# A change to a kernel

A Trainium2 kernel in raw Bass. Each change is traced through the code before it is run; then its result is given, and at the end why.

## The inputs

The reference program's inputs, by name, type and shape:

~~~text
x: float32 [1250, 768]
src: int32 [21250]
dst: int32 [21250]
edge_weight1: float32 [21250, 1]
L0_gnn_W_ah: float32 [768, 768]
L0_gnn_b_ah: float32 [768]
L0_gnn_W0: float32 [768, 768]
L0_gnn_a_src0: float32 [4, 192]
L0_gnn_a_dst0: float32 [4, 192]
L0_gnn_b0: float32 [768]
L0_gnn_W1: float32 [768, 768]
L0_gnn_a_src1: float32 [4, 192]
L0_gnn_a_dst1: float32 [4, 192]
L0_gnn_b1: float32 [768]
L0_gnn_W2: float32 [768, 768]
L0_gnn_a_src2: float32 [4, 192]
L0_gnn_a_dst2: float32 [4, 192]
L0_gnn_b2: float32 [768]
L0_gnn_W_out: float32 [2304, 768]
L0_gnn_b_out: float32 [768]
L0_mix_w_qkv: float32 [2304, 768]
L0_mix_w_proj: float32 [768, 768]
L0_mix_b_proj: float32 [768]
L0_mix_proj_mat: float32 [256, 64]
L0_ffn_switch_w: float32 [768, 8]
L0_ffn_switch_b: float32 [8]
L0_ffn_w1: float32 [8, 768, 384]
L0_ffn_b1: float32 [8, 384]
L0_ffn_w2: float32 [8, 384, 768]
L0_ffn_b2: float32 [8, 768]
~~~

## The kernel

This version passes the check below. Parts that the changes do not touch are left out, as marked.

~~~python
import itertools
from contextlib import ExitStack
import concourse.bass as bass
from concourse import mybir
ALU = mybir.AluOpType
ACT = mybir.ActivationFunctionType
AX = mybir.AxisListType
F32 = mybir.dt.float32
BF16 = mybir.dt.bfloat16
I32 = mybir.dt.int32
U32 = mybir.dt.uint32
U16 = mybir.dt.uint16
N, D, E = 1250, 768, 21250
P = 128
NT = -(-N // P)
# ... lines 16 to 29 left out
EXPERTS, F = 8, 384
# ... lines 31 to 33 left out
EP = 125
# ... lines 35 to 57 left out
PARTS = ((0, 105), (105, 195))
WIDEST = PARTS[0][1]
SLOT_TILES = 2 * EXPERTS
NOWHERE = 4096.0
COUNT_RATE, FIRST_EDGE_RATE, EDGE_RATE, ATTENTION_RATE = 0.6, 1.1, 0.6, 0.5
def rows(t):
    return min(P, N - t * P)
def at(t):
    return slice(t * P, t * P + rows(t))
# ... lines 67 to 275 left out
def row_block(block):
# ... lines 277 to 290 left out
    def one(name):
        return lambda i: [(name, 2 * NT * block + i)]
    yield from in_step([(7, store), (0, load), (4, whole(*(("row_turn",) if block else ("row_turn", "x_in2")))),
                        (6, whole(*(() if block else ("x_bias",)))), (6, one("row_mm")), (5, whole("row_split")),
                        (7, one("row_add"))], 2 * NT, ticks=2)
# ... lines 296 to 300 left out
def last_order():
    u0 = NT * LAYERS
    def one(name):
        return lambda t: [(name, t)]
    def loads(t):
        yield "row_in", u0 + t
        if t in (2, 5, 8):
            yield "w1_in", t // 3
            yield "w2_in", t // 3
            yield "b2_in", t // 3
    def new_x(t):
        yield "row_mm", 2 * (u0 + t) + 1
        yield "row_add", 2 * (u0 + t) + 1
        yield "new_x", t
        yield "new_norm", t
        yield "rows_out", t
    def choose(t):
        yield "logits", t
# ... lines 319 to 326 stand in the diff
    for j in range(4):
        yield "slots_in", j
        yield "own", next(own)
    for e in range(EXPERTS + 1):
        if e < EXPERTS:
            for j in range(2 * e, 2 * e + 2):
                yield "slots_turn", j
                if j + 4 < SLOT_TILES:
                    yield "slots_in", j + 4
                for t in itertools.islice(own, 3):
                    yield "own", t
            yield "hidden", e
            if e == 0:
                for i in range(3, WEIGHT_SETS):
                    yield "w1_in", i
                    yield "w2_in", i
# ... lines 343 to 346 left out
        if e:
            yield "expert_out", e - 1
            if e - 1 + WEIGHT_SETS < EXPERTS:
                yield "w2_in", e - 1 + WEIGHT_SETS
            if e - 1 + 3 < EXPERTS:
                yield "b2_in", e - 1 + 3
# ... lines 353 to 360 left out
        self.engine, self.signals, self.passed = engine, signals, {}
    def wait_ge(self, name, value):
        if self.passed.get(name, 0) < value:
            self.engine.wait_ge(self.signals[name], TAKEN_OVER[name][1] + value if name in TAKEN_OVER else value)
            self.passed[name] = value
SIGNALS = """
set_up pool_set keys edge_cols_in bias_col_in x_in0 x_in1 table_zero same_key placed scatter0 scatter1 ln_stat ln_root
xn_ready turned turned_hi turned_lo w_in0 w_in1 w_in2 w_hi w_lo a_in0 a_in1 wa_sum x1_mm x1_relu x1_hi x1_lo h_set
h_mm h_hi asd_in h_out0 h_out1 h_out2 as_turned as_row as_rows_out as_low_in feats_zero feats_in feats_hi feats_lo
v_set v_mm v_copy v_out0 v_out1 qk_mm qk_square qk_hi qk_lo norm_mm diag_in qk_out0 qk_out1 top_mm k_max top_v top_pe
# ... lines 371 to 377 stand in the diff
""".split()
TAKEN_OVER = {
    "shift_in0": ("x_in0", 80), "shift_in1": ("x_in1", 80),
    "bg_in0": ("a_in0", 64), "bg_in1": ("bias_col_in", 16), "v_in0": ("edge_cols_in", 32),
# ... lines 382 to 393 left out
def program(nc, x, src_rows, dst_rows, src_cols, dst_cols, W_ah, b_ah, Wg, a_src, a_dst, bg, W_out, b_out,
            wT_qkv, wT_proj, b_proj, projT, switch_w, switch_b, w1, b1_cols, w2, b2, out):
    ctx = ExitStack()
    with ctx:
        T, V, A, G = nc.tensor, nc.vector, nc.scalar, nc.gpsimd
        sem = {name: ctx.enter_context(nc.semaphore(name)) for name in SIGNALS}
        sem.update({name: sem[first] for name, (first, _) in TAKEN_OVER.items()})
        bank = [ctx.enter_context(nc.psum_tensor(f"bank{i}", [128, 512], F32)) for i in range(8)]
# ... lines 402 to 410 left out
        mixed_rows = dram("mixed_rows", (N, D))
# ... lines 412 to 414 left out
        base = 16512
        cursor = [base]
# ... lines 417 to 421 left out
        def put(name, shape, dt=F32):
            t = nc.alloc_sbuf_tensor_at(name, shape, dt, offset=cursor[0])
            cursor[0] += size(shape, dt)
            return t
# ... lines 426 to 428 left out
        r_spent = cursor[0]
# ... lines 430 to 434 left out
        over = cursor[0]
        count = put("count", [P, NT, N], U16)
        after_count = cursor[0]
        cursor[0] = over
        cols = [put(f"edge_cols{i}", [EP, CHUNKS], I32) for i in range(2)]
# ... lines 440 to 444 left out
        spare_i, spare = put("spare_i", [EP, 1], I32), put("spare", [EP, 1])
        assert cursor[0] <= after_count
        cursor[0] = over
        w1s, w2s = [put("w1_0", [128, KD, F])], [put("w2_0", [128, KF, D])]
        pm = put("pm", [P, 8, NT])
# ... lines 450 to 462 stand in the diff
        cursor[0] = at_logits
        iota_i = put("iota_i", [P, WIDEST], I32)
        r_a = cursor[0] = after_count
        xs = put("xs", [P, NT, D])
        r_b = cursor[0]
        cursor[0] = r_a
        x1T = [put(f"x1T_{p}", [128, KD, N], BF16) for p in ("hi", "lo")]
        assert cursor[0] <= r_b
        cursor[0] = r_a
        absent = put("absent", [P, NT, N], BF16)
        att1 = put("att1", [P, NT, 128])
        assert cursor[0] <= r_b
        cursor[0] = r_a
# ... lines 476 to 478 left out
        assert cursor[0] <= r_b
        cursor[0] = r_a
        sT_high = put("sT_high", [128, KD // 2, SLOTS])
        sr = [put(f"sr{i}", [P, D]) for i in range(3)]
        assert cursor[0] <= r_b
        cursor[0] = r_b
        wacc = put("wacc", [P, NT, D])
        x2 = wacc
        r_c = cursor[0]
        cursor[0] = r_b
        base_row = [put(f"base_row{i}", [P, D]) for i in range(4)]
        cursor[0] = r_b
        xnT = [put(f"xnT_{p}", [128, KD, N], BF16) for p in ("hi", "lo")]
        assert cursor[0] <= r_c
        cursor[0] = r_b
# ... lines 494 to 498 left out
        cursor[0] = r_b
# ... lines 500 to 503 left out
        cursor[0] = r_c
        wg = [[put(f"wg{i}_{p}", [128, KD, WIDE], BF16) for p in ("hi", "lo")] for i in range(2)]
        r_d = cursor[0]
        cursor[0] = r_c
# ... lines 508 to 512 left out
        cursor[0] = r_c
# ... lines 514 to 516 left out
        cursor[0] = r_c
# ... lines 518 to 522 left out
        cursor[0] = r_c
        xf = put("xf", [P, NT, D])
        mi = [put(f"mi{i}", [P, D]) for i in range(2)]
        assert cursor[0] <= r_d
        cursor[0] = r_c
# ... lines 528 to 530 left out
        cursor[0] = r_d
# ... lines 532 to 539 left out
        after = cursor[0]
        cursor[0] = r5
# ... lines 542 to 548 left out
        cursor[0] = r_d
        sT_low = put("sT_low", [128, KD // 2, SLOTS])
        after_features = cursor[0]
        cursor[0] = r_d
        w_o.insert(0, [put(f"w_o0_{p}", [128, KD, D], BF16) for p in ("hi", "lo")])
        assert cursor[0] <= after_features
        cursor[0] = r_d
        pr, ro = put("pr", [P, N]), put("ro", [P, N])
        mate, won = put("mate", [P, N], BF16), put("won", [P, N], BF16)
        even, win = put("even", [P, P], BF16), put("win", [P, P], BF16)
        cnt = put("cnt", [P, 3, NT])
# ... lines 560 to 568 stand in the diff
        qf = [put(f"qf{i}", [128, 2 * MT, P]) for i in range(4)]
        context = put("context", [128, MT, 2, HD + 1])
        q_max, q_shift = put("q_max", [P, NT, 2]), put("q_shift", [P, NT, 2])
        inv = put("inv", [P, 2, 2])
        assert cursor[0] <= after_features
        cursor[0] = after_features
        hb1 = put("hb1", [P, NT, HW])
        rb1 = [put(f"shift_b1{j}", [P, N]) for j in range(2)]
        assert cursor[0] <= r_e
        cursor[0] = r_e
        h_out = [put(f"h_row{i}", [P, GH, HW]) for i in range(3)]
        r_f = cursor[0]
        cursor[0] = r_e
        hb = [put("hb0", [P, NT, HW]), hb1]
        bgh = [put(f"bgh{i}", [P, GC]) for i in range(2)]
        assert cursor[0] <= r_f
        cursor[0] = after_features
        w1s.append(put("w1_1", [128, KD, F]))
        w2s.append(put("w2_1", [128, KF, D]))
# ... lines 588 to 590 left out
        assert cursor[0] <= r_f
        cursor[0] = r_f
        att = [put("att0", [P, NT, 128]), att1]
        cursor[0] = r_f
# ... lines 595 to 601 left out
        after = cursor[0]
        assert cursor[0] <= 229368
        cursor[0] = r_f
        as_row_sb = put("as_row", [8 * LAYERS, N])
        cursor[0] = r_f
        orow = [put(f"orow{i}", [128, D]) for i in range(2)]
        assert cursor[0] <= r_g
        cursor[0] = r_turned
        orow += [put(f"orow{i}", [128, D]) for i in (2, 3)]
        cursor[0] = r_g
        bo = put("bo", [P, D])
        cursor[0] = r_g
        w1s += [put("w1_2", [128, KD, F]), w1_3, w1_4]
        w2s += [put("w2_2", [128, KF, D]), w2_3, w2_4]
# ... lines 616 to 621 stand in the diff
        identP = ident[0:P, 0:P]
        half_bank = [b[:, :].bitcast(BF16) for b in bank]
        def ident_of(t):
            return ident[0:rows(t), 0:rows(t)]
        def by_tiles(d, t0, t1):
# ... lines 627 to 681 left out
        def tensor_program(engine):
# ... lines 683 to 791 left out
            def top_turn(_):
                pe.wait_ge("top_v", 1)
                T.transpose(bank[5][0:1, 0:P], top[0:P, 0:1], identP).then_inc(sem["top_pe"], 1)
# ... lines 795 to 863 left out
            def q_out(pair, b):
# ... lines 865 to 867 left out
                for u in range(2):
# ... lines 869 to 872 left out
                    for hh in range(2):
                        for m in range(MT):
                            ins = T.matmul(ov[0:R, u, hh, :], qf[q % 4][:, hh * MT + m, 0:R], context[:, m, hh, :],
                                           start=u == 0 and hh == 0 and m == 0, stop=m == MT - 1,
                                           skip_group_check=True)
# ... lines 878 to 904 left out
            def f_turn(t):
                R = rows(t)
                pe.wait_ge("acc_copied", 3 * 2 * LH)
                pe.wait_ge("xf_ready", t + 1)
                for g in range(2):
                    pe.wait_ge("f_hi", 2 * t + g - 1)
# ... lines 911 to 914 left out
            def logits(t):
                R = rows(t)
                pe.wait_ge("switch_in", 32)
                pe.wait_ge("f_hi", 2 * t + 2)
                pe.wait_ge("rank_rows", t)
                for k in range(KD):
                    ins = T.matmul(bank[2][0:R, 0:EXPERTS], fT[t % 2][:, k, 0:R], sw[:, k, :], start=k == 0,
                                   stop=k == KD - 1)
                ins.then_inc(sem["logit_mm"], 1)
            def rank_turn(t):
                R = rows(t)
                pe.wait_ge("route_v", ROUTE_STEPS * (t + 1))
                for a in range(2):
                    ins = T.transpose(bank[2][0:P, a * P:a * P + R], pm[0:R, 1 + a, t:t + 1].broadcast_to([R, P]),
                                      ident_of(t))
                ins.then_inc(sem["rank_turned"], 1)
            def beat_(t):
                R = rows(t)
                pe.wait_ge("ranks", 1 + RANK_STEPS * t + 2)
                pe.wait_ge("row_sum", 2 * NT * LAYERS)
                for u in range(t):
                    for a, beaten in enumerate((mate, won)):
                        ins = T.matmul(bank[7][0:P, u:u + 1], beaten[0:R, at(u)], signs[0:R, a:a + 1],
                                       start=t == 1 and a == 0, stop=t == NT - 1 and a == 1, skip_group_check=True)
# ... lines 939 to 951 stand in the diff
                for g in range(2):
                    pe.wait_ge("slots_lo" if g else "slots_hi", j)
                    for k in range(3):
                        kk = 3 * g + k
                        ins = T.transpose(bank[2 + g][:, k * n:(k + 1) * n],
                                          sr[j % 4][0:n, kk * 128:(kk + 1) * 128], ident[0:n, 0:n])
                    ins.then_inc(sem["slots_turned"], 1)
            def hidden(e):
# ... lines 960 to 962 left out
                for f in range(KF):
                    i = KF * e + f
                    pe.wait_ge("gelu", i - 1)
                    for k in range(KD):
                        ins = T.matmul(bank[i % 2][:, 0:CAP], w1s[e % WEIGHT_SETS][:, k, f * 128:(f + 1) * 128],
                                       sT_of(k)[:, e * CAP:(e + 1) * CAP], start=k == 0, stop=k == KD - 1)
                    ins.then_inc(sem["hid_mm"], 1)
            def expert_out(e):
                pe.wait_ge("gelu", KF * (e + 1))
                pe.wait_ge(f"w2_in{e % WEIGHT_SETS}", 16 * (e // WEIGHT_SETS + 1))
                for part, (r0, r1) in enumerate(PARTS):
# ... lines 974 to 980 left out
            mine = dict(keys_turn=keys_turn, turn=turn, x1=x1, h=h, as_rows=as_rows_, v=v, qk=qk, norms=norms, k_top=k_top, top_turn=top_turn, top_spread=top_spread,
                        count_turn=count_turn, gather=gather, dash=dash, k_sum=k_sum, q_turn=q_turn, q_out=q_out,
                        row_turn=row_turn, row_mm=row_mm, f_turn=f_turn, logits=logits,
                        rank_turn=rank_turn, beat=beat_, map=map_, slots_turn=slots_turn, hidden=hidden, expert_out=expert_out)
# ... lines 985 to 987 left out
        def vector_program(engine):
# ... lines 989 to 995 left out
            def keys(_):
                ve.wait_ge("edge_cols_in", 32)
                V.scalar_tensor_tensor(key_c[:, :], cols[0][:, :], float(N), cols[1][:, :], ALU.mult,
                                       ALU.add).then_inc(sem["keys"], 1)
                ve.wait_ge("pool_set", 5)
                V.tensor_copy(spare[:, :], spare_i[:, :]).then_inc(sem["keys"], 1)
            def ln_stats(b):
# ... lines 1003 to 1016 left out
                V.tensor_scalar(v, v, LN_EPS, None, ALU.add).then_inc(sem["ln_stat"], 1)
# ... lines 1018 to 1020 left out
                V.tensor_tensor(u, v, r, ALU.mult).then_inc(sem["ln_stat"], 1)
                ve.wait_ge("ln_stat", n + 3)
                V.tensor_tensor(u, u, r, ALU.mult).then_inc(sem["ln_stat"], 1)
                ve.wait_ge("ln_stat", n + 4)
                V.tensor_scalar(u, u, -0.5, 1.5, ALU.mult, ALU.add).then_inc(sem["ln_stat"], 1)
                ve.wait_ge("ln_stat", n + 5)
                V.tensor_tensor(r, r, u, ALU.mult).then_inc(sem["ln_stat"], 1)
            def norm(t):
# ... lines 1029 to 1031 left out
                V.tensor_scalar(xn[t % 2][0:R, :], xs[0:R, t, :], stats[0:R, t, 12:13], stats[0:R, t, 14:15],
                                ALU.subtract, ALU.mult).then_inc(sem["xn_ready"], 1)
            def turn(t):
                R = rows(t)
                for g in range(2):
# ... lines 1037 to 1040 left out
                    V.tensor_tensor(xnT[1][:, ks, at(t)], ps, xnT[0][:, ks, at(t)],
                                    ALU.subtract).then_inc(sem["turned_lo"], 1)
            def w_split(j):
                buf, parts = w_views(j)
                ve.wait_ge("w_hi", j + 1)
                V.tensor_tensor(parts[1], buf, parts[0], ALU.subtract).then_inc(sem["w_lo"], 1)
# ... lines 1047 to 1069 left out
            def x1(n):
# ... lines 1071 to 1073 left out
                V.tensor_tensor(x1T[1][:, m, c0:c1], x1f[n % 2][:, 0:c1 - c0], x1T[0][:, m, c0:c1],
                                ALU.subtract).then_inc(sem["x1_lo"], 1)
# ... lines 1076 to 1086 left out
            def as_rows_(_):
                for t in range(NT):
                    R = rows(t)
                    ve.wait_ge("as_turned", t + 1)
                    V.tensor_copy(as_row_sb[:, at(t)], bank[6 + t % 2][0:8 * LAYERS, 0:R]).then_inc(sem["as_row"], 1)
                ve.wait_ge("asd_in", NT * LAYERS)
                for l in range(LAYERS):
                    V.tensor_scalar(as_low[:, :, 4 * l:4 * l + 4], asd[:, :, 8 * l:8 * l + 4], SLOPE - 1.0, None,
                                    ALU.mult).then_inc(sem["as_low_in"], 1)
# ... lines 1096 to 1130 left out
            def norms(m):
                n = m // NC
                which, pair = 1 - n % 2, n // 2
# ... lines 1134 to 1151 left out
            def top_spread(_):
# ... lines 1153 to 1156 left out
                V.tensor_scalar(k_shift[:, :, :], diag[:, 1, :, :], top[0:P, 2:3], -1.0, ALU.add,
                                ALU.mult).then_inc(sem["top_v"], 1)
            def count_(t):
# ... lines 1160 to 1162 left out
                V.tensor_tensor(count[:, t, :], tb[0][:, :], tb[1][:, :], ALU.add).then_inc(sem["counted"], 1)
                ve.wait_ge("counted", 2 * t + 1)
                V.tensor_tensor(count[0:R, t, at(t)], count[0:R, t, at(t)], ident_of(t),
                                ALU.add).then_inc(sem["counted"], 1)
# ... lines 1167 to 1186 left out
            def shifts(l):
# ... lines 1188 to 1192 left out
                V.tensor_tensor(mz[:, :, :], m_col[:, ls, :].rearrange("p h t -> p t h"), ad,
                                ALU.add).then_inc(sem["shift_v"], 1)
# ... lines 1195 to 1199 left out
                V.tensor_tensor(shift[:, :, 0:GH], ad, ms[:, :, :], ALU.subtract).then_inc(sem["shift_v"], 1)
                V.scalar_tensor_tensor(shift[:, :, GH:2 * GH], ad, SLOPE, ms[:, :, :], ALU.mult,
                                       ALU.subtract).then_inc(sem["shift_v"], 1)
# ... lines 1203 to 1221 left out
            def weigh(i):
# ... lines 1223 to 1226 left out
                V.scalar_tensor_tensor(e, e, 1.0, count[:, 2 * pair:2 * pair + 2, ns], ALU.min,
                                       ALU.mult).then_inc(sem["edge_w"], 1)
# ... lines 1229 to 1240 left out
            def q_exp(pair, t):
# ... lines 1242 to 1252 left out
                V.scalar_tensor_tensor(q_shift[0:R, t, :], q_max[0:R, t, :], -1.0, diag[0:R, 0, t, 2 * pair:2 * pair + 2],
                                       ALU.mult, ALU.subtract).then_inc(sem["q_max"], 1)
# ... lines 1255 to 1263 left out
            def out_split(jj):
                ve.wait_ge("out_hi", jj + 1)
                V.tensor_tensor(w_o[jj // KD % 2][1][:, jj % KD, :], st2[jj % 2][:, :],
                                w_o[jj // KD % 2][0][:, jj % KD, :], ALU.subtract).then_inc(sem["out_lo"], 1)
            def x_bias(u):
# ... lines 1269 to 1271 left out
                V.tensor_tensor(xr[u % 2][0:R, :], xr[u % 2][0:R, :], bp[0:R, :], ALU.add).then_inc(sem["x_biased"], 1)
            def row_split(u):
                R = rows(u % NT)
                for g in range(2):
# ... lines 1276 to 1280 left out
                    if u < NT:
                        V.tensor_tensor(lo, ps, hi, ALU.subtract).then_inc(sem["row_lo"], 1)
                    else:
                        V.scalar_tensor_tensor(lo, ps, 0.0, hi, ALU.max, ALU.subtract).then_inc(sem["row_lo"], 1)
            def row_add(i):
# ... lines 1286 to 1291 left out
                if block == 0:
                    ve.wait_ge("x_biased", u + 1)
                    V.tensor_tensor(xr[u % 2][0:R, cs], b, xr[u % 2][0:R, cs], ALU.add).then_inc(sem["row_sum"], 1)
                elif block == 1:
# ... lines 1296 to 1298 left out
                    V.tensor_tensor(wacc[0:R, t, cs], b, bo[0:R, cs], ALU.add).then_inc(sem["row_sum"], 1)
                else:
                    ve.wait_ge("row_sum", i - 2 * NT + 1)
                    V.tensor_tensor(wacc[0:R, t, cs], b, wacc[0:R, t, cs], ALU.add).then_inc(sem["row_sum"], 1)
            def expert_setup(_):
                ve.wait_ge("iotas", 3)
# ... lines 1305 to 1319 stand in the diff
                V.bn_stats(st[:, 6:12], xt[:, D // 2:D]).then_inc(sem["x2"], 1)
                ve.wait_ge("x2", 3 * t + 2)
                V.bn_aggr(st[:, 12:14], st[:, 0:12]).then_inc(sem["x2"], 1)
            def new_norm(t):
# ... lines 1324 to 1326 left out
                ve.wait_ge("x2", 3 * (t + 1))
                V.tensor_scalar(v, v, LN_EPS, None, ALU.add).then_inc(sem["x2_norm"], 1)
                ve.wait_ge("x2_root", t + 1)
                V.reciprocal(r, u).then_inc(sem["x2_norm"], 1)
                ve.wait_ge("x2_norm", n + 2)
                V.tensor_tensor(u, v, r, ALU.mult).then_inc(sem["x2_norm"], 1)
                ve.wait_ge("x2_norm", n + 3)
                V.tensor_tensor(u, u, r, ALU.mult).then_inc(sem["x2_norm"], 1)
                ve.wait_ge("x2_norm", n + 4)
                V.tensor_scalar(u, u, -0.5, 1.5, ALU.mult, ALU.add).then_inc(sem["x2_norm"], 1)
                ve.wait_ge("x2_norm", n + 5)
                V.tensor_tensor(r, r, u, ALU.mult).then_inc(sem["x2_norm"], 1)
                ve.wait_ge("x2_norm", n + 6)
                V.tensor_scalar(xf[0:R, t, :], x2[0:R, t, :], stats3[0:R, t, 12:13], stats3[0:R, t, 14:15],
                                ALU.subtract, ALU.mult).then_inc(sem["xf_ready"], 1)
            def logits(t):
# ... lines 1343 to 1345 left out
                ve.wait_ge("iota_f", 3)
                V.tensor_tensor(lg[0:R, t, :], bank[2][0:R, 0:EXPERTS], sbias[0:R, :],
                                ALU.add).then_inc(sem["route_v"], 1)
            def route(t):
# ... lines 1350 to 1352 left out
                most, prob, which, total = (pm[0:R, i, t:t + 1] for i in (0, 1, 2, 7))
                ve.wait_ge("route_v", n + 1)
                V.tensor_reduce(most, lt, AX.X, ALU.max).then_inc(sem["route_v"], 1)
                ve.wait_ge("iota_f", 2)
                ve.wait_ge("route_v", n + 2)
                V.tensor_scalar(et, lt, most, None, ALU.subtract).then_inc(sem["route_v"], 1)
                V.scalar_tensor_tensor(lt, lt, most, iota8[0:R, :], ALU.is_lt, ALU.max).then_inc(sem["route_v"], 1)
                ve.wait_ge("route_v", n + 4)
                V.tensor_reduce(which, lt, AX.X, ALU.min).then_inc(sem["route_v"], 1)
                ve.wait_ge("route_exp", t + 1)
                V.tensor_reduce(total, et, AX.X, ALU.add).then_inc(sem["route_v"], 1)
                ve.wait_ge("route_v", n + 6)
                V.reciprocal(prob, total).then_inc(sem["route_v"], 1)
            def rank(t):
# ... lines 1367 to 1369 left out
                prob, which = pm[0:R, 1, t:t + 1], pm[0:R, 2, t:t + 1]
                if t == 0:
# ... lines 1372 to 1374 left out
                    V.memset(cnt[:, :, :], 0.0).then_inc(sem["ranks"], 1)
                ve.wait_ge("rank_rows", t + 1)
                ve.wait_ge("ranks", n)
                ve.wait_ge("beat", t - 1)
                V.tensor_scalar(mate[0:R, 0:hi], ro[0:R, 0:hi], which, None, ALU.is_equal).then_inc(sem["ranks"], 1)
                ve.wait_ge("ranks", n + 1)
                for p0, p1, op, j in ((0, lo, ALU.is_ge, 0), (lo, hi, ALU.is_gt, 1)):
                    if p1 > p0:
                        ins = V.scalar_tensor_tensor(won[0:R, p0:p1], pr[0:R, p0:p1], prob, mate[0:R, p0:p1], op,
                                                     ALU.mult, accum_out=cnt[0:R, j, t:t + 1])
                ins.then_inc(sem["ranks"], 1)
                V.scalar_tensor_tensor(even[0:R, 0:R], pr[0:R, lo:hi], prob, mate[0:R, lo:hi], ALU.is_equal,
                                       ALU.mult).then_inc(sem["ranks"], 1)
                ve.wait_ge("pool_set", 10)
                ve.wait_ge("ranks", n + 3)
                V.scalar_tensor_tensor(win[0:R, 0:R], even[0:R, 0:R], 1.0, earlier[0:R, 0:R], ALU.mult, ALU.mult,
                                       accum_out=cnt[0:R, 2, t:t + 1]).then_inc(sem["ranks"], 1)
            def ranked(_):
                ve.wait_ge("ranks", RANK_STEPS * NT + 1)
                V.tensor_reduce(pm[:, 3, :], cnt[:, :, :].rearrange("p a t -> p t a"), AX.X,
                                ALU.add).then_inc(sem["slotted"], 1)
                ve.wait_ge("beat", NT - 1)
                ve.wait_ge("slotted", 1)
                V.tensor_tensor(pm[:, 3, 0:NT - 1], pm[:, 3, 0:NT - 1], bank[7][:, 0:NT - 1],
                                ALU.add).then_inc(sem["slotted"], 1)
                ve.wait_ge("slotted", 2)
# ... lines 1401 to 1424 stand in the diff
                ve.wait_ge("map_mm", 1)
# ... lines 1426 to 1436 stand in the diff
                e, s0, n = slots_of(j)
                ve.wait_ge("slots_turned", 2 * j + 2)
                V.tensor_copy(sT_high[:, :, s0:s0 + n],
                              bank[3][:, 0:3 * n].rearrange("p (k n) -> p k n", k=3)).then_inc(sem["slots_lo"], 1)
            def expert_out(e):
                ve.wait_ge(f"b2_in{e % 3}", 16 * (e // 3 + 1))
                for part, (r0, r1) in enumerate(PARTS):
# ... lines 1444 to 1446 left out
                    for half, cs in halves_of(D):
                        i = 4 * e + 2 * part + half
                        ve.wait_ge("out2_mm", i + 1)
                        V.tensor_tensor(orow[o][0:n, cs], bank[4 + i % 4][0:n, 0:HROWS], b2r[e % 3][0:n, cs],
                                        ALU.add).then_inc(sem["expert_row"], 1)
# ... lines 1452 to 1454 left out
                    ve.wait_ge("mapped", 3)
                    V.scalar_tensor_tensor(orow[o][0:n, :], orow[o][0:n, :], gate[0:n, j:j + 1], base_row[j % 4][0:n, :],
                                           ALU.mult, ALU.add).then_inc(sem["ended"], 1)
            mine = dict(edge_z=edge_z, keys=keys, ln_stats=ln_stats, norm=norm, turn=turn, w_split=w_split, h_set=h_set,
# ... lines 1459 to 1463 left out
                        rank=rank, ranked=ranked, mapped=mapped, own=own_, slots_turn=slots_turn,
# ... lines 1465 to 1468 left out
        def scalar_program(engine):
# ... lines 1470 to 1642 left out
            def new_norm(t):
                se.wait_ge("x2_norm", 6 * t + 1)
                A.activation(stats3[:, t, 15:16], stats3[:, t, 13:14], ACT.Sqrt).then_inc(sem["x2_root"], 1)
            def f_turn(t):
                R = rows(t)
                se.wait_ge("logit_mm", t - 1)
                for g in range(2):
                    se.wait_ge("f_turned", 2 * t + g + 1)
                    A.activation(fT[t % 2][:, 3 * g:3 * g + 3, 0:R],
                                 bank[g][:, 0:3 * P].rearrange("p (k n) -> p k n", k=3)[:, :, 0:R],
                                 ACT.Copy).then_inc(sem["f_hi"], 1)
            def route(t):
                R = rows(t)
                se.wait_ge("route_v", ROUTE_STEPS * t + 3)
                A.activation(ex[0:R, t, :], ex[0:R, t, :], ACT.Exp).then_inc(sem["route_exp"], 1)
            def rank_turn(t):
                R = rows(t)
                se.wait_ge("row_mm", 2 * NT * LAYERS)
                se.wait_ge("rank_turned", t + 1)
                for a, row in enumerate((pr, ro)):
                    ins = A.activation(row[:, at(t)], bank[2][0:P, a * P:a * P + R], ACT.Copy)
                ins.then_inc(sem["rank_rows"], 1)
# ... lines 1665 to 1686 left out
        def gpsimd_program(engine):
            ge = Waits(engine, sem)
            G.memset(ident[:, :], 0.0).then_inc(sem["pool_set"], 1)
            ge.wait_ge("pool_set", 1)
            G.affine_select(out=ident[:, :], in_=ident[:, :], compare_op=ALU.not_equal, fill=1.0, base=0,
                            pattern=[[-1, 128]], channel_multiplier=1).then_inc(sem["pool_set"], 1)
            G.memset(later[:, :], 1.0).then_inc(sem["pool_set"], 1)
            ge.wait_ge("pool_set", 3)
            G.affine_select(out=later[:, :], in_=later[:, :], compare_op=ALU.is_ge, fill=LATER, base=0,
                            pattern=[[1, EP]], channel_multiplier=-1).then_inc(sem["pool_set"], 1)
            G.iota(spare_i[:, :], pattern=[[0, 1]], base=N * N, channel_multiplier=1).then_inc(sem["pool_set"], 1)
            def edges_in(_):
# ... lines 1699 to 1702 left out
                for table in tables:
# ... lines 1704 to 1706 left out
                    G.dma_start(table[N * N:, :], none[0:EP, 0:1]).then_inc(sem["table_zero"], 16)
                G.memset(halves[:, :], 1.0).then_inc(sem["pool_set"], 1)
                ge.wait_ge("pool_set", 6)
                G.affine_select(out=halves[:, 0:1], in_=halves[:, 0:1], compare_op=ALU.is_ge, fill=0.0, base=63,
                                pattern=[[0, 1]], channel_multiplier=-1).then_inc(sem["pool_set"], 1)
                ge.wait_ge("pool_set", 7)
                G.affine_select(out=halves[:, 1:2], in_=halves[:, 1:2], compare_op=ALU.is_ge, fill=0.0, base=-64,
                                pattern=[[0, 1]], channel_multiplier=1).then_inc(sem["pool_set"], 1)
            def place_(q):
                ge.wait_ge("table_zero", 32 * TABLES)
                ge.wait_ge("placed", q + 1)
                for c in range(q * CP, min((q + 1) * CP, CHUNKS)):
                    i = c % TABLES
                    ge.wait_ge(f"scatter{i}", 16 * (c // TABLES))
                    G.indirect_dma_start(tables[i], bass.IndirectOffsetOnAxis(place[:, c:c + 1], axis=0),
                                         amount16[:, c:c + 1], None, compute_op=ALU.add).then_inc(sem[f"scatter{i}"], 16)
            def finish(H):
# ... lines 1724 to 1728 left out
                for ws, R in groups:
                    v = nb[0:R, ws, 0:GC]
                    ins = G.tensor_tensor(v, v, rinv[0:R, half, ws].unsqueeze(2).broadcast_to([R, ws.stop - ws.start, GC]),
                                          ALU.mult)
                ins.then_inc(sem["node_scaled"], 1)
                ge.wait_ge("node_scaled", H + 1)
                for ws, R in groups:
                    v = nb[0:R, ws, 0:GC]
                    ins = G.tensor_tensor(v, v, bgh[lh % 2][0:R, :].unsqueeze(1).broadcast_to([R, ws.stop - ws.start, GC]),
                                          ALU.add)
                ins.then_inc(sem["node_bias"], 1)
            def expert_setup(_):
# ... lines 1741 to 1747 stand in the diff
                G.affine_select(out=earlier[:, :], in_=earlier[:, :], compare_op=ALU.is_gt, fill=0.0, base=0,
                                pattern=[[-1, P]], channel_multiplier=1).then_inc(sem["pool_set"], 1)
            def slots_in(j):
                n = slots_of(j)[2]
                ge.wait_ge("rows_out", 32 * NT)
                ge.wait_ge("mapped", 1)
                ge.wait_ge("slots_turned", 2 * (j - 3))
                G.indirect_dma_start(sr[j % 4][0:n, :], None, xf_rows,
                                     bass.IndirectOffsetOnAxis(from_row[0:n, j:j + 1], axis=0)
                                     ).then_inc(sem[f"slots_in{j % 4}"], 16)
            def base_in(j):
                n = slots_of(j)[2]
                ge.wait_ge("own_out", 16 * NT)
                ge.wait_ge("ended", j - 3)
                G.indirect_dma_start(base_row[j % 4][0:n, :], None, x2_rows,
                                     bass.IndirectOffsetOnAxis(from_row[0:n, j:j + 1], axis=0)
                                     ).then_inc(sem[f"base_in{j % 4}"], 16)
            def expert_out(e):
                for j in range(2 * e, 2 * e + 2):
                    n = slots_of(j)[2]
                    ge.wait_ge("mapped", 2)
                    ge.wait_ge("ended", j + 1)
                    G.indirect_dma_start(out, bass.IndirectOffsetOnAxis(to_row[0:n, j:j + 1], axis=0),
# ... lines 1771 to 1777 left out
        def sync_program(engine):
# ... lines 1779 to 1783 left out
            def x_in(_):
                for t in range(NT):
                    S.dma_start(xs[0:rows(t), t, :], x[at(t), :]).then_inc(sem[f"x_in{t // BATCH}"], 16)
# ... lines 1787 to 1799 left out
            def h(i):
# ... lines 1801 to 1803 left out
                S.dma_start(h_rows[l, at(t), :, :], h_out[i % 3][0:rows(t), :, :]).then_inc(sem[f"h_out{i % 3}"], 16)
# ... lines 1805 to 1925 left out
            def x_in2(u):
                sy.wait_ge(f"mixed_out{u % 2}", 16 * (u // 2))
                S.dma_start(xr[u % 2][0:rows(u), :], x[at(u), :]).then_inc(sem[f"x_again{u % 2}"], 16)
            def mix_store(u):
                sy.wait_ge("row_sum", 2 * u + 2)
                S.dma_start(mixed_rows[at(u), :], xr[u % 2][0:rows(u), :]).then_inc(sem[f"mixed_out{u % 2}"], 16)
            def attention_over():
                sy.wait_ge("node_out0", 16 * LH)
                sy.wait_ge("node_out1", 32 * LH)
# ... lines 1935 to 1939 left out
            def rows_over():
                sy.wait_ge("rows_out", 32 * NT)
                sy.wait_ge("own", NT)
# ... lines 1943 to 1952 left out
            def w2_in(e):
                i = e % WEIGHT_SETS
                if e == 3:
                    rows_over()
                sy.wait_ge("out2_mm", 4 * (e - WEIGHT_SETS + 1))
                S.dma_start(w2s[i][:, :, :], w2[e].rearrange("(k p) d -> p k d", p=128)).then_inc(sem[f"w2_in{i}"], 16)
            def b2_in(e):
# ... lines 1960 to 1971 stand in the diff
                S.dma_start(xf_rows[at(t), :], xf[0:R, t, :]).then_inc(sem["rows_out"], 16)
                S.dma_start(x2_rows[at(t), :], x2[0:R, t, :]).then_inc(sem["rows_out"], 16)
            def own_(t):
                sy.wait_ge("own", t + 1)
                S.dma_start(out[at(t), :], x2[0:rows(t), t, :]).then_inc(sem["own_out"], 16)
            mine = dict(edges_in=edges_in, x_in=x_in, w_load=w_load, w_part=w_part, a_in=a_in, h=h, as_rows=as_rows_,
                        feats_in=feats_in, v=v, qk_store=qk_store, count=count_, ab_in=ab_in, shifts=shifts,
# ... lines 1979 to 1985 stand in the diff
            sy.wait_ge("own_out", 16 * NT)
            for o in range(OUT_ROWS):
                sy.wait_ge(f"expert_out{o}", 16 * (SLOT_TILES // OUT_ROWS))
        block = ctx.enter_context(nc.Block())
# ... lines 1990 to 1995 left out
def kernel(**inputs):
# ... lines 1997 to 2001 left out
    laid = {
        "x": g["x"], "src_rows": g["src"], "dst_rows": g["dst"],
        "src_cols": g["src"].reshape(CHUNKS, EP).T, "dst_cols": g["dst"].reshape(CHUNKS, EP).T,
        "W_ah": g["L0_gnn_W_ah"], "b_ah": g["L0_gnn_b_ah"].reshape(KD, 128).T,
# ... lines 2006 to 2028 left out
~~~

## The check

Each version is built for the chip and then run in the instruction-level simulator with its race detector on. The run must end, and the outputs must be finite and agree with the reference within bounds. A version can fail by a data race, a semaphore race, a deadlock, NaN or inf, wrong values, a read of memory that it has not written, or a refusal by the build. The simulator fills memory that was never written with NaN and refuses most reads of bytes that still belong to an earlier tile.

## Change 1, to the kernel above

~~~diff
--- before.py
+++ after.py
@@ -319,8 +319,8 @@
         yield "route", t
     yield from in_step([(0, loads), (1, lambda t: [("row_turn", u0 + t), ("row_split", u0 + t)]),
                         (2, lambda t: [("row_mm", 2 * (u0 + t)), ("row_add", 2 * (u0 + t))]),
-                        (3, one("f_turn")), (4, one("rank_turn")), (5, one("beat")), (2, new_x), (3, choose),
-                        (4, one("rank"))], NT)
+                        (1, one("mixed_in")), (3, one("f_turn")), (4, one("rank_turn")), (5, one("beat")),
+                        (4, one("rank")), (2, new_x), (3, choose)], NT)
     for name in ("ranked", "map", "mapped"):
         yield name, 0
     own = iter(range(NT))
@@ -371,7 +371,7 @@
 tab_in0 tab_in1 counted count_copied count_turned absent_in ab_in0 ab_in1 edge_max shift_v shift_turned
 shift_out node_bias node_out0 node_out1 mix_bias_in x_biased b1_in bo_in switch_in w1_in0
 w1_in1 w1_in2 w1_in3 w1_in4 w2_in0 w2_in1 w2_in2 w2_in3 w2_in4 b2_in0 b2_in1 b2_in2 mixed_in0 mixed_in1 x2 x2_norm
-x2_root xf_ready f_hi route_v route_exp rank_turned rank_rows ranks beat slotted rows_out map_mm mapped own own_out base_in0 base_in1 base_in2 base_in3 ended slots_in0 slots_in1
+x2_root xf_ready f_hi route_v route_exp rank_turned rank_rows ranks beat slotted rows_out map_mm mapped own own_out mixed_in2 base_in0 base_in1 base_in2 base_in3 ended slots_in0 slots_in1
 slots_in2 slots_in3 slots_turned slots_hi slots_lo gelu out2_mm expert_row expert_out0 expert_out1 expert_out2
 expert_out3 iotas iota_f keys_turned ident_half k_in0
 k_in1 h_in0 h_in1 k_feat edge_z node_scaled
@@ -450,13 +450,15 @@
         b1c = put("b1c", [128, EXPERTS, KF])
         sw, sbias = put("sw", [128, KD, EXPERTS]), put("sbias", [P, EXPERTS])
         iota8i, iota8 = put("iota8i", [P, EXPERTS], I32), put("iota8", [P, EXPERTS])
-        idx_i, idx = put("idx_i", [P, NT], I32), put("idx", [P, NT])
+        idx_i, idx = put("idx_i", [P, 2, NT], I32), put("idx", [P, 2, NT], BF16)
+        rank16, tile16 = put("rank16", [P, NT], BF16), put("tile16", [P, NT], BF16)
+        share16 = put("share16", [P, 3, NT], BF16)
         at_logits = cursor[0]
         lg, ex = put("lg", [P, NT, EXPERTS]), put("ex", [P, NT, EXPERTS])
         earlier = put("earlier", [P, P])
         stats3 = put("stats3", [P, NT, 16])
         b2r = [put("b2r0", [128, D])]
-        iota_row = put("iota_row", [P, WIDEST])
+        iota_row = put("iota_row", [P, WIDEST], BF16)
         to_row, from_row = (put(name, [P, SLOT_TILES], U32) for name in ("to_row", "from_row"))
         gate = put("gate", [P, SLOT_TILES])
         assert cursor[0] <= after_count
@@ -560,9 +562,9 @@
         signs = put("signs", [P, 2], BF16)
         assert cursor[0] <= after_features
         cursor[0] = r_d
-        on_row = put("on_row", [P, NT, WIDEST])
-        on_tile = put("on_tile", [P, NT, SLOT_TILES])
-        in_tile = put("in_tile", [P, NT, 2 * SLOT_TILES])
+        on_row = put("on_row", [P, NT, WIDEST], BF16)
+        on_tile = put("on_tile", [P, NT, SLOT_TILES], BF16)
+        in_tile = put("in_tile", [P, 5, NT, SLOT_TILES], BF16)
         assert cursor[0] <= after_features
         cursor[0] = r_d
         ef = [put(f"ef{i}", [P, 2, FEATS]) for i in range(4)]
@@ -616,6 +618,9 @@
         assert cursor[0] <= after
         cursor[0] = r_spent
         hT = [put(f"hT{i}", [128, KF, CAP]) for i in range(2)]
+        assert cursor[0] <= over
+        cursor[0] = r_spent
+        mi.append(put("mi2", [P, D]))
         assert cursor[0] <= over
         cursor[0] = r_zero
         sr.append(put("sr3", [P, D]))
@@ -939,13 +944,16 @@
                 if t:
                     ins.then_inc(sem["beat"], 1)
             def map_(_):
-                pe.wait_ge("slotted", 10)
                 pe.wait_ge("row_sum", 2 * NT * (LAYERS + 1))
-                for t in range(NT):
-                    R = rows(t)
-                    ins = T.matmul(bank[5][0:WIDEST, 0:2 * SLOT_TILES], on_row[0:R, t, :], in_tile[0:R, t, :],
-                                   start=t == 0, stop=t == NT - 1)
-                ins.then_inc(sem["map_mm"], 1)
+                for a, (which, c) in enumerate((((0, 1), 0), ((2, 3, 4), SLOT_TILES))):
+                    pe.wait_ge("slotted", 9 + 7 * a)
+                    for t in range(NT):
+                        R = rows(t)
+                        for i in which:
+                            ins = T.matmul(bank[5][0:WIDEST, c:c + SLOT_TILES], on_row[0:R, t, :], in_tile[0:R, i, t, :],
+                                           start=t == 0 and i == 0, stop=t == NT - 1 and i == which[-1],
+                                           skip_group_check=True)
+                    ins.then_inc(sem["map_mm"], 1)
             def slots_turn(j):
                 n = slots_of(j)[2]
                 pe.wait_ge(f"slots_in{j % 4}", 16 * (j // 4 + 1))
@@ -1305,15 +1313,15 @@
                 V.memset(stats3[:, :, :], 1.0)
                 V.memset(pm[:, :, :], 0.0)
                 V.tensor_scalar(iota8[:, :], iota8i[:, :], 1.0 / EXPERTS, None, ALU.mult).then_inc(sem["iota_f"], 1)
-                V.tensor_scalar(idx[:, :], idx_i[:, :], -NOWHERE, None, ALU.add).then_inc(sem["iota_f"], 1)
+                V.tensor_copy(idx[:, :, :], idx_i[:, :, :]).then_inc(sem["iota_f"], 1)
                 V.tensor_copy(iota_row[:, :], iota_i[:, :]).then_inc(sem["iota_f"], 1)
             def new_x(t):
                 R = rows(t)
                 st = stats3[0:R, t, :]
                 xt = x2[0:R, t, :]
                 ve.wait_ge("row_sum", 2 * (NT * LAYERS + t + 1))
-                ve.wait_ge(f"mixed_in{t % 2}", 16 * (t // 2 + 1))
-                V.scalar_tensor_tensor(xt, wacc[0:R, t, :], 0.0, mi[t % 2][0:R, :], ALU.max,
+                ve.wait_ge(f"mixed_in{t % 3}", 16 * (t // 3 + 1))
+                V.scalar_tensor_tensor(xt, wacc[0:R, t, :], 0.0, mi[t % 3][0:R, :], ALU.max,
                                        ALU.add).then_inc(sem["x2"], 1)
                 ve.wait_ge("x2", 3 * t + 1)
                 V.bn_stats(st[:, 0:6], xt[:, 0:D // 2])
@@ -1401,24 +1409,35 @@
                 V.tensor_scalar(pm[:, 4, :], pm[:, 3, :], float(CAP), None, ALU.is_lt).then_inc(sem["slotted"], 1)
                 V.tensor_scalar(pm[:, 6, :], pm[:, 3, :], float(WIDEST), None, ALU.is_ge).then_inc(sem["slotted"], 1)
                 ve.wait_ge("slotted", 4)
-                V.scalar_tensor_tensor(pm[:, 5, :], pm[:, 6, :], -float(WIDEST), pm[:, 3, :], ALU.mult,
+                V.scalar_tensor_tensor(rank16[:, :], pm[:, 6, :], -float(WIDEST), pm[:, 3, :], ALU.mult,
                                        ALU.add).then_inc(sem["slotted"], 1)
-                V.scalar_tensor_tensor(pm[:, 7, :], pm[:, 2, :], float(SLOT_TILES), pm[:, 6, :], ALU.mult,
+                V.scalar_tensor_tensor(tile16[:, :], pm[:, 2, :], float(SLOT_TILES), pm[:, 6, :], ALU.mult,
                                        ALU.add).then_inc(sem["slotted"], 1)
                 ve.wait_ge("slotted", 6)
+                V.tensor_tensor(on_tile[:, :, :], iota_row[:, 0:SLOT_TILES].unsqueeze(1).broadcast_to([P, NT, SLOT_TILES]),
+                                tile16[:, :].unsqueeze(2).broadcast_to([P, NT, SLOT_TILES]),
+                                ALU.is_equal).then_inc(sem["slotted"], 1)
                 V.tensor_tensor(on_row[:, :, :], iota_row[:, :].unsqueeze(1).broadcast_to([P, NT, WIDEST]),
-                                pm[:, 5, :].unsqueeze(2).broadcast_to([P, NT, WIDEST]),
+                                rank16[:, :].unsqueeze(2).broadcast_to([P, NT, WIDEST]),
                                 ALU.is_equal).then_inc(sem["slotted"], 1)
-                V.tensor_tensor(on_tile[:, :, :], iota_row[:, 0:SLOT_TILES].unsqueeze(1).broadcast_to([P, NT, SLOT_TILES]),
-                                pm[:, 7, :].unsqueeze(2).broadcast_to([P, NT, SLOT_TILES]),
-                                ALU.is_equal).then_inc(sem["slotted"], 1)
-                ve.wait_ge("slotted", 8)
-                for a, of_token in enumerate((idx[:, :], pm[:, 1, :])):
-                    V.tensor_tensor(in_tile[:, :, a * SLOT_TILES:(a + 1) * SLOT_TILES], on_tile[:, :, :],
-                                    of_token.unsqueeze(2).broadcast_to([P, NT, SLOT_TILES]),
-                                    ALU.mult).then_inc(sem["slotted"], 1)
+                ve.wait_ge("slotted", 7)
+                def of_tile(i, what):
+                    return V.tensor_tensor(in_tile[:, i, :, :], on_tile[:, :, :],
+                                           what.unsqueeze(2).broadcast_to([P, NT, SLOT_TILES]), ALU.mult)
+                of_tile(0, idx[:, 0, :])
+                of_tile(1, idx[:, 1, :]).then_inc(sem["slotted"], 1)
+                V.tensor_copy(share16[:, 0, :], pm[:, 1, :]).then_inc(sem["slotted"], 1)
+                ve.wait_ge("slotted", 10)
+                V.tensor_tensor(pm[:, 0, :], pm[:, 1, :], share16[:, 0, :], ALU.subtract).then_inc(sem["slotted"], 1)
+                ve.wait_ge("slotted", 11)
+                V.tensor_copy(share16[:, 1, :], pm[:, 0, :]).then_inc(sem["slotted"], 1)
+                ve.wait_ge("slotted", 12)
+                V.tensor_tensor(share16[:, 2, :], pm[:, 0, :], share16[:, 1, :], ALU.subtract).then_inc(sem["slotted"], 1)
+                ve.wait_ge("slotted", 13)
+                for i in range(3):
+                    of_tile(2 + i, share16[:, i, :]).then_inc(sem["slotted"], 1)
                 V.tensor_tensor(pm[:, 5, :], pm[:, 4, :], pm[:, 1, :], ALU.mult).then_inc(sem["slotted"], 1)
-                ve.wait_ge("slotted", 11)
+                ve.wait_ge("slotted", 17)
                 V.tensor_tensor(pm[:, 6, :], pm[:, 1, :], pm[:, 5, :], ALU.subtract).then_inc(sem["slotted"], 1)
             def mapped(_):
                 at_tile, share = bank[5][0:WIDEST, 0:SLOT_TILES], bank[5][0:WIDEST, SLOT_TILES:2 * SLOT_TILES]
@@ -1426,11 +1445,12 @@
                 V.tensor_scalar(from_row[0:WIDEST, :], at_tile, NOWHERE + 0.25, N - 0.75, ALU.add,
                                 ALU.min).then_inc(sem["mapped"], 1)
                 V.tensor_scalar(to_row[0:WIDEST, :], at_tile, NOWHERE + 0.25, None, ALU.add).then_inc(sem["mapped"], 1)
+                ve.wait_ge("map_mm", 2)
                 V.tensor_copy(gate[0:WIDEST, :], share).then_inc(sem["mapped"], 1)
             def own_(t):
                 R = rows(t)
                 ve.wait_ge("rows_out", 32 * NT)
-                ve.wait_ge("slotted", 12)
+                ve.wait_ge("slotted", 18)
                 V.scalar_tensor_tensor(x2[0:R, t, :], xf[0:R, t, :], pm[0:R, 6, t:t + 1], x2[0:R, t, :], ALU.mult,
                                        ALU.add).then_inc(sem["own"], 1)
             def slots_turn(j):
@@ -1741,7 +1761,8 @@
                 ge.wait_ge("node_out0", 16 * LH)
                 ge.wait_ge("node_out1", 32 * LH)
                 G.iota(iota8i[:, :], pattern=[[1, EXPERTS]], base=0, channel_multiplier=0).then_inc(sem["iotas"], 1)
-                G.iota(idx_i[:, :], pattern=[[P, NT]], base=0, channel_multiplier=1).then_inc(sem["iotas"], 1)
+                G.iota(idx_i[:, 0, :], pattern=[[P, NT]], base=-int(NOWHERE), channel_multiplier=0)
+                G.iota(idx_i[:, 1, :], pattern=[[0, NT]], base=0, channel_multiplier=1).then_inc(sem["iotas"], 1)
                 G.iota(iota_i[:, :], pattern=[[1, WIDEST]], base=0, channel_multiplier=0).then_inc(sem["iotas"], 1)
                 G.memset(earlier[:, :], 1.0).then_inc(sem["pool_set"], 1)
                 ge.wait_ge("pool_set", 9)
@@ -1960,12 +1981,13 @@
                 attention_over()
                 sy.wait_ge("expert_row", 4 * (e - 2))
                 S.dma_start(b2r[e % 3][:, :], b2[e].partition_broadcast(128)).then_inc(sem[f"b2_in{e % 3}"], 16)
-            def new_x(t):
-                R = rows(t)
+            def mixed_in(t):
+                R = rows(t)
+                attention_over()
                 sy.wait_ge("mixed_out0", 16 * HALF)
                 sy.wait_ge("mixed_out1", 16 * HALF)
-                sy.wait_ge("x2", 3 * (t - 2) + 1)
-                S.dma_start(mi[t % 2][0:R, :], mixed_rows[at(t), :]).then_inc(sem[f"mixed_in{t % 2}"], 16)
+                sy.wait_ge("x2", 3 * (t - 3) + 1)
+                S.dma_start(mi[t % 3][0:R, :], mixed_rows[at(t), :]).then_inc(sem[f"mixed_in{t % 3}"], 16)
             def rows_out(t):
                 R = rows(t)
                 sy.wait_ge("xf_ready", t + 1)
@@ -1979,7 +2001,7 @@
                         head_in=head_in, finish=finish, pair_in=pair_in, divide=divide,
                         mix_bias=mix_bias, out_load=out_load, row_in=row_in, x_in2=x_in2,
                         mix_store=mix_store, expert_setup=expert_setup, out_bias_in=out_bias_in, w1_in=w1_in,
-                        w2_in=w2_in, b2_in=b2_in, new_x=new_x, rows_out=rows_out, own=own_)
+                        w2_in=w2_in, b2_in=b2_in, mixed_in=mixed_in, rows_out=rows_out, own=own_)
             for name, *where in ORDER:
                 if name in mine:
                     mine[name](*where)
~~~

### Trace

1. Hunks in order.
- `last_order`: adds `mixed_in` at lag 1 and lists `rank` ahead of `new_x` and `choose`.
- `SIGNALS`: adds `mixed_in2`.
- `idx` becomes [P, 2, NT] BF16, `rank16`, `tile16`, `share16` are new, and `iota_row` is BF16.
- `on_row`, `on_tile` become BF16, and `in_tile` becomes [P, 5, NT, 16] BF16, at `r_d`.
- `mi2` is placed at `r_spent`, over `hT`.
- `map_`: two groups in `bank[5]`, columns 0:16 and 16:32, waits on `slotted` 9 and 16, two `map_mm` increments.
- `expert_setup` and `new_x` on VectorE: `idx` by copy, `mi` by `t % 3`.
- `ranked`: `slotted` now counts to 18.
- `mapped`: adds a wait `map_mm` 2; `own_` waits for 18.
- GpSimd: two iotas into `idx_i`, one increment.
- Sync: `new_x` becomes `mixed_in`, with three slots and `attention_over()`.

2. The `slotted` count in `ranked`, instruction by instruction. 1 reduce, 2 add, 3 `pm[:,4]`, 4 `pm[:,6]`, 5 `rank16`, 6 `tile16`, 7 `on_tile`, 8 `on_row`, 9 `of_tile(1)`, 10 `share16[0]`, 11 `pm[:,0]`, 12 `share16[1]`, 13 `share16[2]`, 14 to 16 `of_tile(2..4)`, 17 `pm[:,5]`, 18 `pm[:,6]`. Does each reader wait for its writer? `of_tile` follows `wait_ge("slotted", 7)`, which covers `on_tile`. The share chain waits 10, 11, 12, 13, each for the write just before. `map_` waits `9 + 7 * a`: 9 covers `on_row` and planes 0, 1, and 16 covers planes 2 to 4. `of_tile(0)` has no increment and sits ahead of `of_tile(1)`; the Trainium skill (PSUM — Partial Sum Buffer) gives the VectorE queue as strict FIFO. `own_` waits for 18, the last write of `pm[:,6]`. All counts agree.

3. Values in bf16. `idx[:,0]` is -4096 + 128t: t=0 gives -4096, t=1 gives -3968 = -31·128, t=9 gives -2944 = -23·128, all exact. `idx[:,1]` is the partition, 0 to 127, exact. The sum is token - 4096, as before. `iota_row` holds 0 to 104. `rank16` below 105 is exact; a rank less 105 that is 105 or more rounds to 105 or more and matches no column. `tile16` is at most 15. Three bf16 pieces carry `prob` to about fp32 width. No value moves.

4. The flags in `bank[5]`. `start=t == 0 and i == 0` is set only on the first matmul of group 0. It clears the written bits of the whole bank on partitions 0 to 127, since 105 rows touch four quadrants. Group 1 (i = 2, 3, 4) never starts, finds the bits of columns 16:32 clear, overwrites on its first matmul and adds after. The columns are disjoint, so the sums are right.

5. Readers of `bank[5]` against group 1. TensorE in `map_`:
- waits `slotted` 9, runs 20 matmuls into `bank[5][0:105, 0:16]`, and increments `map_mm` to 1;
- waits `slotted` 16, runs 30 matmuls into `bank[5][0:105, 16:32]`, and increments `map_mm` to 2.

VectorE in `mapped`:
- `ve.wait_ge("map_mm", 1)`;
- two `tensor_scalar` reads of `at_tile = bank[5][0:WIDEST, 0:SLOT_TILES]`, into `from_row` and `to_row`;
- only then `ve.wait_ge("map_mm", 2)` and the copy of `share`.

Does anything hold the two reads off the 30 matmuls? `mapped` comes after `ranked` on VectorE, so `slotted` has been driven to 16 and beyond by the time the reads issue. That same value releases group 1 on TensorE. Group 1 waits on nothing from `mapped`, and the reads wait only for `map_mm` 1. The new wait for 2 stands one place too late to cover them. Both sides touch bank 5, partitions 0 to 104, so all four quadrants are shared. The Trainium skill (PSUM — Partial Sum Buffer) states that a TensorE write and a VectorE read on one bank and quadrant collide even at disjoint columns, and that the guard has to be by bank, not by address. In the passing code the single increment came after the last matmul into the bank, so the reads followed all writes. After the change the reads of columns 0:16 and the writes of columns 16:32 are unordered: a PSUM bank conflict.

6. The slots of `mi`. Sync `mixed_in(t)` waits `x2` ≥ 3(t-3)+1. For t=0 and t=2 the value is negative and `Waits` skips it, the slots being fresh. For t=3 it is 1, the read of `mi[0]` in `new_x(0)`. For t=9 it is 19, the first increment of `new_x(6)`, slot 0. VectorE waits `mixed_in{t % 3}` ≥ 16(t//3+1): t=4 gives `mixed_in1` 32, t=9 gives `mixed_in0` 64. One DMA is in flight per semaphore, because each waits for the reader of the one before. No semaphore race arises here.

7. Can `mixed_in` at lag 1 block the sync queue? `mixed_in(t)` needs `new_x(t-3)`, which needs `row_in` of tile t-3, issued earlier at lag 0. `rows_out(t-1)` stands behind it and is not needed by `new_x(t-3)`. The waits point backwards only.

8. `mi2` over `r_spent`. It takes 768·4 = 3072 bytes, against two `hT` of KF·CAP·4 bytes each, with CAP 195 from `PARTS` and KF 3: 4680 bytes that already fit. The earlier tenants of the region (lines 430 to 434) are left out; the added `attention_over()` is the printed guard. The writer of `hT` is left out; it follows `hid_mm`, which follows the gathers that wait `rows_out` 32·NT, after the last `new_x`.

9. `rank` ahead of `new_x` and `choose`. `in_step` is left out; the numbers are read as lags. `rank(t)` waits `rank_rows` t+1, from `rank_turn(t)` at the same lag and listed earlier. `rank_turn(t)` waits for `route(t)` of the previous tick. `logits(t+1)` waits `rank_rows` t+1 as before. `beat(t)` waits `ranks` of the previous tick. No cycle forms. The waits before the `cnt` memset at t=0 are left out.

10. Space and aliasing at `r_d`. `on_row` is 2100 bytes, `on_tile` 320, `in_tile` 1600: 4020 against 4200+640+1280 = 6120 before. All of it lies within `pr` (5000 bytes), which `rank` finishes reading before `wait_ge("ranks", RANK_STEPS * NT + 1)`. The region under `over` changes by +40 (`idx_i`), +20, +20, +60 and -210: it shrinks.

11. The iotas. The first write into `idx_i[:, 0, :]` carries no increment; the next instruction on the same partitions does, and `iotas` still totals 3 before `V.tensor_copy(idx…)`. Each GpSimd core handles both on its own partitions in turn. All new matmul operands are bf16 in SBUF with fp32 output in PSUM, which is legal.

12. Weighing. Counts, flags, values, slots and space close on printed lines; steps 8 and 9 leave unseen lines. Step 5 does not close: the `from_row` and `to_row` reads of `bank[5]` and the second matmul group into the same bank have no semaphore between them on any schedule. The bytes are disjoint, so the values may come out right, and the failure depends on the bank rule alone, which the check counts as a data race. The forecast is a PSUM bank conflict in `map_`/`mapped`.

Verdict before the run: it fails with a data race (chance of passing: 17 in 100).

### Result

The version failed with a data race.

~~~text
PsumBankConflict: PSUM bank conflict (core 0): DVE READ(bank5) and the earlier PE WRITE(bank5) both use PSUM bank 5, partitions 0-31, and nothing orders them: the earlier instruction is PE instruction #7284 and engine DVE is only synchronized with PE instructions through #7264.
Prior Instruction I-8725 :  PE Matmult out=[dt.float32@bank5_set+16:[[512, 105], [1, 16]]] in=[dt.bfloat16@in_tile_210_set+576:[[800, 128], [1, 16]], dt.bfloat16@on_row_208_set+630:[[1050, 128], [1, 105]]] start_tensor_calc=False stop_tensor_calc=False tile_size=(128, 128) tile_position=(0, 0) 
Current Instruction I-13007 : DVE TensorScalarPtr wait:S[map_mm]>=1 out=[dt.uint32@from_row_95_set:[[16, 105], [1, 16]]] in=[dt.float32@bank5_set:[[512, 105], [1, 16]], 4096.25, 1249.25] op0=AluOpType.add reverse0=False op1=AluOpType.min reverse1=False apply_transpose=False is_tensor_scalar_addr=False is_scalar_tensor_tensor=False is_tensor_tensor_scan=False negate_second_output=False  update:S[mapped]++1
~~~

## Trying a fix

Step 5 found it. DVE's wait `map_mm` >= 1 covers PE through #7264; PE #7284, 20 matmuls on, writes bank 5 from column 16, reading `in_tile` plane 3, tile 6. Group 1 needs another bank: `bank[7]`, spent once `slotted` reaches 2, keeps the early reads.

~~~diff
--- before.py
+++ after.py
@@ -951,6 +951,6 @@
                         R = rows(t)
                         for i in which:
-                            ins = T.matmul(bank[5][0:WIDEST, c:c + SLOT_TILES], on_row[0:R, t, :], in_tile[0:R, i, t, :],
-                                           start=t == 0 and i == 0, stop=t == NT - 1 and i == which[-1],
+                            ins = T.matmul(bank[5 + 2 * a][0:WIDEST, c:c + SLOT_TILES], on_row[0:R, t, :], in_tile[0:R, i, t, :],
+                                           start=t == 0 and i == which[0], stop=t == NT - 1 and i == which[-1],
                                            skip_group_check=True)
                     ins.then_inc(sem["map_mm"], 1)
@@ -1441,5 +1441,5 @@
                 V.tensor_tensor(pm[:, 6, :], pm[:, 1, :], pm[:, 5, :], ALU.subtract).then_inc(sem["slotted"], 1)
             def mapped(_):
-                at_tile, share = bank[5][0:WIDEST, 0:SLOT_TILES], bank[5][0:WIDEST, SLOT_TILES:2 * SLOT_TILES]
+                at_tile, share = bank[5][0:WIDEST, 0:SLOT_TILES], bank[7][0:WIDEST, SLOT_TILES:2 * SLOT_TILES]
                 ve.wait_ge("map_mm", 1)
                 V.tensor_scalar(from_row[0:WIDEST, :], at_tile, NOWHERE + 0.25, N - 0.75, ALU.add,
~~~

Bank 5 gets its last map write before `map_mm` 1, and bank 7 is read only after `map_mm` 2. Group 1 waits for `slotted` 16, past the read of the beat sums, and now starts its own group. The risk is `expert_out` overwriting bank 7 before `share` is copied; its guard is left out, but its bank 5 write comes earlier in the same queue and likely needed the same guard. No count or space total moves. Chance of passing: 87 in 100.

The patched version passed the check.

The pass confirms that separate banks end the conflict; the patched version was not run on a chip. The patch cures the fault: `from_row` and `to_row` are still computed while the second group may run, so nothing of the change is given up and no wait is added. The forecast looked for the guard of bank 7 in the left-out lines of `expert_out`, but printed lines already order it. TensorE's `slots_turn(1)` waits for `slots_lo` 1, which VectorE gives in `slots_turn(0)`, behind the copy of `share` in its queue, and `expert_out(0)` follows `slots_turn(1)` in TensorE's queue. No other printed place needs mending.

## Why change 1 failed

The Trainium skill (PSUM — Partial Sum Buffer) states the rule: a TensorE write and a VectorE read in one bank and quadrant collide even at disjoint columns, so the guard goes by bank. Before the change, the single `map_mm` increment followed the last matmul into the bank and protected the reads.

The fault is real on a chip when the two overlap: the same page gives a `PSUM_COLLISION` error and mostly wrong data for colliding reads (not run).

The trace in hindsight. Step 5 decided it, and its count of 30 unguarded matmuls holds.

Steps 8 and 9 met left-out lines: the earlier tenants of `r_spent`, the writer of `hT`, `in_step`, and the waits before the `cnt` memset. The patched version keeps `mi2`, the new order and the `slotted` counts, so those doubts close for the simulator. Step 4, on two groups sharing one start in `bank[5]`, stays unconfirmed by a finished run, since the patched version gives each group its own bank and start. The trace named no second fault, and the patched version showed none.

To carry over. When one matmul group is split into two with a semaphore increment each, so that a reader can start early, check which PSUM bank and quadrants the later group writes. A reader of the same bank and quadrants must be ordered against the later group, even at disjoint columns: for instance it waits for the last increment, or the later group waits for the reader. To keep the early read without such a wait, give the later group a bank of its own, with its own start.
